# A change to a kernel

A Trainium2 kernel in raw Bass. Each change is traced through the code before it is run; then its result is given, and at the end why.

## The inputs

From the reference program:

~~~python
kernel_name = 'mk_conv_seq_d4_conv_nchw512_r2_6983b7'
~~~

The reference program's inputs, by name, type and shape:

~~~text
x: float32 [8, 256, 32, 32]
L0_conv_w_proj: float32 [256, 768]
L0_conv_b_proj: float32 [768]
L0_conv_w_out: float32 [256, 256]
L0_conv_b_out: float32 [256]
L1_conv_gn_w: float32 [256]
L1_conv_gn_b: float32 [256]
L1_conv_wq: float32 [256, 256]
L1_conv_bq: float32 [256]
L1_conv_wk: float32 [256, 256]
L1_conv_bk: float32 [256]
L1_conv_wv: float32 [256, 256]
L1_conv_bv: float32 [256]
L1_conv_wo: float32 [256, 256]
L1_conv_bo: float32 [256]
L2_conv_f_w: float32 [256, 256]
L2_conv_f_b: float32 [256]
L2_conv_g_w: float32 [256, 256]
L2_conv_g_b: float32 [256]
L2_conv_h_w: float32 [256, 256]
L2_conv_h_b: float32 [256]
L2_conv_o_w: float32 [256, 256]
L2_conv_o_b: float32 [256]
L3_conv_w_qk: float32 [256, 256]
L3_conv_b_qk: float32 [256]
L3_conv_w_v: float32 [256, 256]
L3_conv_b_v: float32 [256]
L3_conv_mix_weight: float32 [2, 32]
L3_conv_w_out: float32 [256, 256]
L3_conv_bn_weight: float32 [256]
L3_conv_bn_bias: float32 [256]
~~~

## The kernel

This version passes the check below. Parts that the changes do not touch are left out, as marked.

~~~python
from contextlib import ExitStack
import concourse.bass as bass
from concourse import mybir
F32 = mybir.dt.float32
F32R = mybir.dt.float32r
ALU = mybir.AluOpType
ACT = mybir.ActivationFunctionType
X = mybir.AxisListType.X
P = 128
B = 8
C = 256
N = 1024
CT = C // P
NT = N // P
HALF = N // 2
HEADS = 8
D = C // HEADS
G = P // D
NG = HEADS // G
IMAX = 96
NMAX = 2 * NT
K0 = IMAX + NMAX
HT = NT // 2
SEG = D // HT
UNITS = [(g, half) for g in range(NG) for half in range(2)]
# ... lines 26 to 29 left out
WIN = 16
POOLED = 16
N2 = POOLED * POOLED
def adder(g, half, jt, pair):
    if jt == 0 or jt >= SUMMED:
        return None
    if (g, half) == UNITS[-1]:
        return "pool" if pair == 0 and jt % 2 == 0 else "vector"
    return "pool" if pair == 0 or jt in POOL_BOTH else "vector"
def next_unit(g, half):
    k = UNITS.index((g, half)) + 1
    return UNITS[k] if k < len(UNITS) else None
def last_unit(g, half):
    k = UNITS.index((g, half))
# ... lines 44 to 55 stand in the diff
        for jt in range(NT):
            for pair in range(2):
                s += [("st0", *u, jt, pair)]
                s += [("s0", *rows_of(next_unit(*u), 2 * jt + pair))] if next_unit(*u) else []
                s += [("pv0", *u, 0)] if (jt, pair) == (1, 0) else []
            s += [("pv0", *u, jt - 1)] if jt > 1 else []
            s += [("ex0", *last_unit(*u))] if last_unit(*u) and jt == 1 else []
            s += [("out0", 0)] if u == UNITS[-1] and jt == 4 else []
        s += [("pv0", *u, NT - 1), ("m0", *next_unit(*u)), ("den0", *u)] if next_unit(*u) else (
            [("den0", *u), ("pv0", *u, NT - 1)])
    s += [("ex0", *UNITS[-1]), ("out0", 1)]
    for layer in (1, 2):
# ... lines 68 to 70 left out
        s += [("s", layer, it) for it in range(NT)] + [("v", layer, 1)]
# ... lines 72 to 79 left out
def scalar_steps():
    s = [("qk0_hi", t, g) for g in range(NG) for t in range(2)]
    s += [("v0_kept", k) for k in range(4)]
    for u in UNITS:
# ... lines 84 to 87 left out
    s += [("pv0_out", *UNITS[-1]), ("res_hi", *UNITS[-1])]
# ... lines 89 to 94 left out
            s += [("exp_hi", layer, n), ("exp", layer, n)]
            s += [("pv_out", layer, 0)] if n == NT // 2 else []
        s += [("feat_hi", layer + 1, 0, ct) for ct in range(CT)] + [("exp", layer, NT - 1), ("exp_hi", layer, NT - 1)]
        s += [("pv_out", layer, 1)] + ([("v_hi", 2, 0)] if layer == 1 else [])
        s += [("feat_hi", layer + 1, 1, ct) for ct in range(CT)]
    s += [("kt_exp", 0), ("x_hi", 0), ("x_hi", 1), ("kt_exp", 1), ("mix_exp",), ("smt_hi", 0), ("g_hi", 0), ("g_hi", 1)]
# ... lines 101 to 109 stand in the diff
            s += [("rec0", *last), ("rows0", *last)] if last and jt == 0 else []
            s += [("res", *last)] if last and jt == 2 else []
            for pair in range(2):
                s += [("max0", *rows_of(following, 2 * jt + pair))] if following else []
                s += [("add0", *u, jt - 1, pair)] if jt and adder(*u, jt - 1, pair) == "vector" else []
# ... lines 115 to 121 stand in the diff
    s += [("x1", 1, ct) for ct in range(CT)] + [("stat", 1, 1, ct) for ct in range(CT)]
    for layer in (1, 2):
        s += [("mv", layer, 0), ("mv", layer, 1)]
        s += [("gn_dev",), ("gn",)] if layer == 1 else []
        s += [("var", layer)]
        s += [("inv_std", layer), ("newton", layer, 0), ("newton", layer, 1), ("newton", layer, 2)]
# ... lines 128 to 133 left out
        s += [("max", layer, it) for it in range(NT)]
        s += [("neg_hi", layer), ("neg_copy", layer), ("neg_lo", layer), ("max_in", layer), ("v_lo", layer, 1)]
# ... lines 136 to 146 left out
    s += [("mv", 3, 0), ("mv", 3, 1), ("win_max", 1), ("kt_sub", 1), ("x_lo", 0), ("x_lo", 1), ("qv_in",)]
# ... lines 148 to 153 left out
def pool_steps():
    s = [("add0", *u, jt, pair) for u in UNITS for jt in range(NT) for pair in range(2)
# ... lines 156 to 158 left out
class Steps:
    def __init__(self, names):
        assert len(set(names)) == len(names)
        self.names, self.count, self.place = names, len(names), {n: k + 1 for k, n in enumerate(names)}
    def at(self, b, *name):
        return (b + 1) * self.count + self.place[name]
    def before(self, b, *name):
        return b * self.count + self.place[name]
    def start(self):
        self.todo = list(self.names)
    def one(self, *name):
        assert self.todo.pop(0) == name, name
        return 1
# ... lines 172 to 184 left out
def conv_seq_kernel(nc, x, L0_w_proj, L0_b_proj, L0_w_out, L0_b_out, L1_gn_w, L1_gn_b, L1_wq, L1_bq,
# ... lines 186 to 188 left out
    tensor, scalar, vector, gps = (Steps(f()) for f in (tensor_steps, scalar_steps, vector_steps, pool_steps))
# ... lines 190 to 193 left out
    def leaver(b, *name):
# ... lines 195 to 198 left out
        return engine, (steps.at if k >= SLOTS else steps.before)(b, *step)
    x_v = x.rearrange("b (t p) h w -> b p t (h w)", p=P)
    out_v = out.rearrange("b (t p) h w -> b p t (h w)", p=P)
    z_dram = nc.dram_tensor("z_scratch", (B, P, CT, N), F32, kind="Internal").ap()
    w3f_dram = nc.dram_tensor("w3f_scratch", (P, CT, 2 * C), F32, kind="Internal").ap()
    wo3_dram = nc.dram_tensor("wo3_scratch", (P, CT, C), F32, kind="Internal").ap()
    x3_dram = nc.dram_tensor("x3_scratch", (B, P, CT, N), F32, kind="Internal").ap()
    with ExitStack() as ctx:
        def sb(name, shape, dt=F32):
            return ctx.enter_context(nc.sbuf_tensor(name, shape, dt))
        def sem(name):
            return ctx.enter_context(nc.semaphore(name))
        def share(*uses):
            made = {}
            for use in uses[:-1]:
                with ExitStack() as short:
                    for name, shape, dt in use:
                        made[name] = short.enter_context(nc.sbuf_tensor(name, shape, dt))
            for name, shape, dt in uses[-1]:
                made[name] = sb(name, shape, dt)
            return made
        w0h = sb("w0h", [P, CT, 3, C], F32R)
        w0l = sb("w0l", [P, CT, 3, C], F32R)
        wo0h = sb("wo0h", [P, CT, C], F32R)
        wo0l = sb("wo0l", [P, CT, C], F32R)
        wqk = {(l, t, s): sb(f"w_{l}{t}{s}", [P, CT, C], F32R) for l in (1, 2) for t in "qkv" for s in "hl"}
        w3h = sb("w3h", [P, CT, C], F32R)
        w3l = sb("w3l", [P, CT, C], F32R)
        ident = sb("ident", [P, P])
        ones = sb("ones", [P, P])
        ones_r = sb("ones_r", [P, P], F32R)
        gn_avg = sb("gn_avg", [P, P])
        gn_rest = sb("gn_rest", [P, P])
        heads_mask = sb("heads_mask", [P, P])
        mix_own = sb("mix_own", [P, P])
        mix_other = sb("mix_other", [P, P])
        mixcol = sb("mixcol", [P, 2])
        mask8 = sb("mask8", [NMAX, NT])
        segment = sb("segment", [P, 2 * D - SEG])
        seg_own = sb("seg_own", [P, HT])
        cols = sb("cols", [P, 48])
# ... lines 240 to 251 stand in the diff
                       [("fin_split", [P, 2, CT, N], F32)], [("acc0", [P, 2, 2, N], F32)])
        xh, xl, acc0, fin_split = (shared[n] for n in ("xh", "xl", "acc0", "fin_split"))
        shared = share([("side_front", [P, 3 * N + HALF], F32), ("rows0", [P, HT, P], F32)],
                       [("fin_side", [P, 2, CT, N], F32)], [("side", [P, 2, CT, N], F32R)])
        side, rows0, fin_side = shared["side"], shared["rows0"], shared["fin_side"]
        shared = share([("stage", [P, 32 * C], F32)],
                       [("p0", [P, DEPTH, 2, N], F32)],
                       [("fin_qk", [P, 2, 2, CT, N], F32)],
                       [("qk_r", [P, 2, 2, CT, N], F32R)])
        stage, p0, qk_r, fin_qk = (shared[n] for n in ("stage", "p0", "qk_r", "fin_qk"))
        shared = share([("vh", [P, NT, C], F32R), ("vl", [P, NT, C], F32R), ("ph", [P, 2, N], F32R),
                        ("pl", [P, 2, N], F32R), ("p12", [P, 2, N], F32), ("tmp", [P, N], F32),
                        ("acc", [P, N], F32)],
                       [("kt", [P, NT, C], F32), ("zbuf", [P, CT, N], F32), ("qv", [P, 2, 2 * C], F32),
# ... lines 266 to 268 left out
                       [("before_fin", [P, 4 * N], F32), ("fin_rest", [P, 3, 2, CT, N], F32)],
                       [("stack", [P, 2, NG, G, N], F32R)])
        vh, vl, ph, pl, p12, tmp, acc = (shared[n] for n in ("vh", "vl", "ph", "pl", "p12", "tmp", "acc"))
        kt, zbuf, qv, xp, row_sum, mtm, gh, gl, w3f, wo3 = (
            shared[n] for n in ("kt", "zbuf", "qv", "xp", "row_sum", "mtm", "gh", "gl", "w3f", "wo3"))
        fin_rest, stack = shared["fin_rest"], shared["stack"]
        fin = [(v[:, 0], v[:, 1]) for v in (fin_side, fin_qk[:, 1], fin_split, fin_qk[:, 0],
                                            fin_rest[:, 0], fin_rest[:, 1], fin_rest[:, 2])]
        fin.append((zbuf[:], act[:]))
        FIN_ORDER = [B - 1, *range(B - 1)]
        tile = [ctx.enter_context(nc.psum_tensor(f"tile{k}", [P, N], F32)) for k in range(SLOTS)]
        pv = ctx.enter_context(nc.psum_tensor("pv", [P, N], F32))
        names = ["bq0", "bk0", "bv0", "bo0", "gnw", "gnb", "bq1", "bk1", "bv1", "bo1", "bq2", "bk2",
                 "bv2", "bo2", "b3", "bnw", "bnb", "bvo1", "bvo2", "scale", "shift", "bnscale", "bnshift"]
# ... lines 283 to 298 stand in the diff
        tensor_done = sem("tensor_done"); scalar_done = sem("scalar_done")
        vector_done = sem("vector_done"); pool_done = sem("pool_done")
        w3_kept = sem("w3_kept"); w3_back = sem("w3_back")
        x_loaded = sem("x_loaded"); act_loaded = sem("act_loaded")
        stacked = [[sem(f"stacked{g}{h}") for h in range(G)] for g in range(NG)]
        key_ones_in = sem("key_ones_in")
        x3_stored = sem("x3_stored"); z_stored = sem("z_stored")
        bn_in = [sem(f"bn_in{b}") for b in range(B - 1)]; bn_steps = sem("bn_steps"); bn_scaled = sem("bn_scaled")
        bn_added = sem("bn_added"); stored = sem("stored")
        NVEC = 3 * G + 14 + G + 2
# ... lines 309 to 312 left out
        def _(sp):
            sp.dma_start(stage[:, 0:3 * U].rearrange("p (t n) -> p t n", t=CT),
                         L0_w_proj.rearrange("(t p) n -> p t n", p=P)).then_inc(weights_in[0], 16)
            for k, w in enumerate((L0_w_out, L1_wq, L1_wk, L1_wo, L2_f_w, L2_g_w, L2_o_w, L3_w_qk,
                                   L3_w_v, L3_w_out, L1_wv, L2_h_w)):
                sp.dma_start(stage[:, (3 + k) * U:(4 + k) * U].rearrange("p (t n) -> p t n", t=CT),
                             w.rearrange("(t p) n -> p t n", p=P)).then_inc(weights_in[1 + k], 16)
            sp.dma_start(x_in[:], x_v[0]).then_inc(x_loaded, 16)
            hb = L0_b_proj.rearrange("(t h s d) -> s h d t", t=CT, h=G, s=3)
            for s, name in enumerate(("bq0", "bk0", "bv0")):
                for h in range(G):
                    sp.dma_start(col(name)[D * h:D * h + D, :], hb[s, h]).then_inc(vectors_in, 16)
            for name, v in (("bo0", L0_b_out), ("gnw", L1_gn_w), ("gnb", L1_gn_b), ("bq1", L1_bq),
                            ("bk1", L1_bk), ("bv1", L1_bv), ("bo1", L1_bo), ("bq2", L2_f_b), ("bk2", L2_g_b),
                            ("bv2", L2_h_b), ("bo2", L2_o_b), ("b3", L3_b_qk), ("bnw", L3_bn_w), ("bnb", L3_bn_b)):
                sp.dma_start(col(name), v.rearrange("(t p) -> p t", p=P)).then_inc(vectors_in, 16)
            for h in range(G):
                sp.dma_start(mixcol[D * h:D * h + D, :], L3_mix.rearrange("m d -> d m")).then_inc(vectors_in, 16)
            for k, v in enumerate((L3_b_qk, L3_b_v)):
                sp.dma_start(b3row[:, k * C:(k + 1) * C],
                             v.rearrange("(a n) -> a n", a=1).broadcast_to((P, C))).then_inc(vectors_in, 16)
            sp.wait_ge(setup_scalar, 19)
# ... lines 335 to 352 stand in the diff
                sp.dma_start(wo3[:], wo3_dram).then_inc(w3_back, 16)
                sp.dma_start(x_in[:], x_v[0 if last else b + 1]).then_inc(x_loaded, 16)
                if last:
# ... lines 356 to 361 stand in the diff
                batch(b, False)
            batch(B - 1, True)
            sp.wait_ge(x3_stored, 16 * (B - 1))
            sp.wait_ge(z_stored, 16 * (B - 1))
            for b, (z_in, x3_in) in enumerate(fin[:B - 1]):
                if b == 0:
                    sp.wait_ge(tensor_done, tensor.at(B - 1, "v", 2, 1))
                elif b == 1:
                    sp.wait_ge(tensor_done, tensor.at(B - 1, "st", 2, NT - 1))
                elif b == 2:
                    sp.wait_ge(vector_done, vector.at(B - 1, "x_lo", CT - 1))
                elif b == 3:
                    sp.wait_ge(tensor_done, tensor.at(B - 1, "z", CT - 1))
                sp.dma_start(z_in, z_dram[b]).then_inc(bn_in[b], 16)
                sp.dma_start(x3_in, x3_dram[b]).then_inc(bn_in[b], 16)
            for k, b in enumerate(FIN_ORDER):
                for ct in range(CT):
                    sp.wait_ge(bn_added, CT * k + ct + 1)
                    sp.dma_start(out_v[b][:, ct], fin[b][0][:, ct, :]).then_inc(stored, 16)
            sp.wait_ge(stored, 16 * CT * B)
        @block.gpsimd
        def _(pool):
# ... lines 384 to 391 left out
            note(pe.memset(ones[:], 1.0))
# ... lines 393 to 401 left out
            for m, w in ((gn_avg, 8), (heads_mask, D)):
# ... lines 403 to 409 left out
            pe.memset(win_r[:, 0:1], 1.0).then_inc(pool_done, gps.count)
            with pool.Fori(0, B) as b:
                gps.start()
                for u in UNITS:
                    for jt in range(1, SUMMED):
                        for pair in range(2):
# ... lines 416 to 420 left out
                            if jt > 1:
                                if adder(*u, jt - 1, pair) == "pool":
                                    pool.wait_ge(pool_done, gps.at(b, "add0", *u, jt - 1, pair))
# ... lines 424 to 426 left out
                            first = p0[:, 0, pair, :] if jt == 1 else total
                            pe.tensor_tensor(total, first, p0[:, jt % DEPTH, pair, :], ALU.add
                                             ).then_inc(pool_done, gps.one("add0", *u, jt, pair))
# ... lines 430 to 432 left out
                for k in range(10):
# ... lines 434 to 440 left out
                    if k:
                        pool.wait_ge(pool_done, gps.at(b, "pool", k - 1, CT - 1))
                    for ct in range(CT):
# ... lines 444 to 450 left out
                        pe.tensor_tensor(o, i0, i1, op).then_inc(pool_done, gps.one("pool", k, ct))
# ... lines 452 to 454 left out
                pe.tensor_tensor(w, w, win_r[:, 0:w4].rearrange("p (w a) -> p w a", a=1).broadcast_to((P, w4, WIN)),
                                 ALU.mult).then_inc(pool_done, gps.one("sm", 0))
                assert not gps.todo
        @block.scalar
        def _(act_e):
            sc = nc.scalar
            ID = ACT.Identity
            def tile_wait(b, *name):
                act_e.wait_ge(tensor_done, tensor.at(b, *name))
                return tile[slot(*name)][:]
# ... lines 465 to 473 left out
            sc.activation(ones_r[:], ones[:], ID).then_inc(setup_scalar, 1)
# ... lines 475 to 497 left out
            sc.activation(pairs[:, 46:47], ones[:, 0:1], ID).then_inc(scalar_done, scalar.count)
            with act_e.Fori(0, B) as b:
                scalar.start()
                def qk0_hi(t, g):
                    sc.activation(qk_r[:, t, 0, g, :], tile_wait(b, "qk0", t, g), ID, bias=col(("bq0", "bk0")[t], g)
                                  ).then_inc(scalar_done, scalar.one("qk0_hi", t, g))
# ... lines 504 to 506 left out
                act_e.wait_ge(vector_done, vector.before(b, "x_lo", 1))
                for k in range(4):
                    sc.activation(v0[:, 2 * k:2 * k + 2, :].rearrange("p t n -> p (t n)"), tile_wait(b, "v0", k)[:, 0:HALF],
                                  ID).then_inc(scalar_done, scalar.one("v0_kept", k))
                def summed(u, jt, pair):
                    if jt >= SUMMED:
                        act_e.wait_ge(tensor_done, tensor.at(b, "den0", *u))
                    elif adder(*u, max(jt, 1), pair) == "pool":
                        act_e.wait_ge(pool_done, gps.at(b, "add0", *u, max(jt, 1), pair))
                    else:
                        act_e.wait_ge(vector_done, vector.at(b, "add0", *u, max(jt, 1), pair))
                def exp0(u, jt, pair):
# ... lines 519 to 522 left out
                    sc.activation(p0[:, jt % DEPTH, pair, :], tile_wait(b, "st0", *u, jt, pair), ACT.Exp,
                                  scale=float(D) ** -0.5).then_inc(scalar_done, scalar.one("exp0", *u, jt, pair))
# ... lines 525 to 548 left out
                for layer in (1, 2):
# ... lines 550 to 557 left out
                    for t in range(2):
                        for ct in range(CT):
                            sc.activation(qk_r[:, t, 0, ct, :], tile_wait(b, "qk", layer, t, ct), ID,
                                          bias=col(f"b{'qk'[t]}{layer}", ct)
                                          ).then_inc(scalar_done, scalar.one("qk_hi", layer, t, ct))
                    def v_hi(l, k):
                        sc.activation(vh[:, 4 * k:4 * k + 4, :].rearrange("p t n -> p (t n)"),
                                      tile_wait(b, "v", l, k), ID).then_inc(scalar_done, scalar.one("v_hi", l, k))
# ... lines 566 to 575 left out
                    sc.activation(pairs[:, 46:47], ones[:, 0:1], ACT.Exp).then_inc(scalar_done, scalar.one("exp_table", layer))
# ... lines 577 to 582 left out
                    for n in range(NT):
# ... lines 584 to 589 left out
                        scores = tile_wait(b, "st", layer, n)
# ... lines 591 to 612 left out
                def smt_hi(ct):
                    sc.activation(qk_r[:, 0, 0, ct, :], tile_wait(b, "smt", ct), ID
# ... lines 615 to 617 left out
                gt = tile_wait(b, "g")
# ... lines 619 to 622 left out
                for ct in range(CT):
                    sc.activation(zbuf[:, ct, :], tile_wait(b, "z", ct), ID
# ... lines 625 to 637 left out
        def _(dve):
            ve = nc.vector
# ... lines 640 to 662 left out
            for m in range(2):
                for dst, src in ((mix_own, m), (mix_other, 1 - m)):
                    v = lambda w: w[:].rearrange("p (h m e) -> p m h e", h=G, m=2)[:, m]
                    TS(v(dst), v(heads_mask), mixcol[:, src:src + 1], None, ALU.mult).then_inc(setup_vector, 1)
            TT(gn_rest[:], ident[:], gn_avg[:], ALU.subtract).then_inc(setup_vector, 1)
            first_rows = ident[:].rearrange("p (h t e) -> p h t e", h=G, e=SEG)[:, :, :, 0]
            TT(seg_own[:], first_rows[:, 0], first_rows[:, 1], ALU.add).then_inc(setup_vector, 1)
            for h in range(2, G):
                dve.wait_ge(setup_vector, 20 + h)
                TT(seg_own[:], seg_own[:], first_rows[:, h], ALU.add).then_inc(setup_vector, 1)
            TT(mask8[:], ident[0:NMAX, 0:NT], ident[0:NMAX, NT:NMAX], ALU.add).then_inc(setup_vector, 1)
# ... lines 674 to 677 left out
            STT(b3_parts[:], tmp[:, 0:C], ident[:, D:D + 1], acc[:, 0:C], ALU.mult, ALU.add).then_inc(setup_vector, 1)
# ... lines 679 to 681 left out
            ve.memset(small[:], 0.0)
            ve.memset(pairs[:, 47:48], 1.0).then_inc(vector_done, vector.count)
            with dve.Fori(0, B) as b:
                vector.start()
                def own(*step):
                    dve.wait_ge(vector_done, vector.at(b, *step))
                def tile_wait(*name):
                    dve.wait_ge(tensor_done, tensor.at(b, *name))
                    return tile[slot(*name)]
                def scalar_wait(*step):
                    dve.wait_ge(scalar_done, scalar.at(b, *step))
                def qk0_lo(t, g):
# ... lines 694 to 706 stand in the diff
                    ve.tensor_copy(negmax[:, 0:heads, 0, ts], f(hi)).then_inc(vector_done, vector.one("neg_copy", *key))
                    STT(negmax[:, 0:heads, 1, ts], m3, -1.0, f(hi), ALU.mult, ALU.subtract
                        ).then_inc(vector_done, vector.one("neg_lo", *key))
                def spread(dst, src, ts):
                    n = ts.stop - ts.start
                    return TT(dst.rearrange("p (t n) -> p t n", t=n),
                              src.rearrange("p (a n) -> p a n", a=1).broadcast_to((NMAX, n, P)),
                              mask8[:, ts].rearrange("p (t a) -> p t a", a=1).broadcast_to((NMAX, n, P)), ALU.mult)
                def add0(u, jt, pair):
# ... lines 716 to 718 left out
                    if jt > 1:
                        if adder(*u, jt - 1, pair) == "vector":
                            own("add0", *u, jt - 1, pair)
                        else:
                            dve.wait_ge(pool_done, gps.at(b, "add0", *u, jt - 1, pair))
                    total = acc0[:, u[1], pair, :]
                    first = p0[:, 0, pair, :] if jt == 1 else total
                    TT(total, first, p0[:, jt % DEPTH, pair, :], ALU.add
# ... lines 727 to 733 stand in the diff
                               ).then_inc(vector_done, vector.one("max_rows", g, half, h))
                def inverse0(u):
                    den = tile_wait("den0", *u)
                    ve.reciprocal(rec0[:], den[:, 0:P]).then_inc(vector_done, vector.one("rec0", *u))
                    own("rec0", *u)
                    TT(rows0[:], rec0[:].rearrange("p (a n) -> p a n", a=1).broadcast_to((P, HT, P)),
                       seg_own[:].rearrange("p (t a) -> p t a", a=1).broadcast_to((P, HT, P)), ALU.mult
                       ).then_inc(vector_done, vector.one("rows0", *u))
                def normalise0(u):
                    scalar_wait("pv0_out", *u)
                    ex = tile_wait("ex0", *u)
# ... lines 745 to 751 left out
                def x1(k):
                    if k == 0:
                        dve.wait_ge(act_loaded, 16 * b + 16)
                    t = tile_wait("out0", k)
# ... lines 756 to 759 left out
                def statistics(layer, k):
                    for ct in range(CT):
                        ve.bn_stats(stats[:, ct, k, :], act[:, ct, k * HALF:(k + 1) * HALF]
                                    ).then_inc(vector_done, vector.one("stat", layer, k, ct))
                def aggregate(layer):
                    own("stat", layer, 1, CT - 1)
# ... lines 766 to 779 stand in the diff
                    last, following = last_unit(*u), next_unit(*u)
                    for jt in range(NT):
                        if last and jt == 0:
                            inverse0(last)
                        elif last and jt == 2:
                            normalise0(last)
                        for pair in range(2):
                            if following:
                                max0(*rows_of(following, 2 * jt + pair))
# ... lines 789 to 792 left out
                        if not following and jt == 5:
                            x1(0)
                    if following:
                        max_rows(*following)
                own("x1", 0, CT - 1)
                statistics(1, 0)
                inverse0(UNITS[-1])
                normalise0(UNITS[-1])
                res_lo(*UNITS[-1])
                x1(1)
                own("x1", 1, CT - 1)
                statistics(1, 1)
                for layer in (1, 2):
# ... lines 806 to 818 left out
                    own("mv", layer, 1)
                    if layer == 1:
                        t = tile_wait("gn")
                        ve.tensor_copy(gdev, t[:, 2:4]).then_inc(vector_done, vector.one("gn_dev"))
# ... lines 823 to 827 left out
                    else:
                        TS(veps, mv[:, :, 1], 1e-5, None, ALU.add).then_inc(vector_done, vector.one("var", 2))
                        mean = mv[:, :, 0]
                    scalar_wait("std", layer)
                    ve.reciprocal(y0, y2).then_inc(vector_done, vector.one("inv_std", layer))
                    own("inv_std", layer)
                    TT(y1, y0, y0, ALU.mult).then_inc(vector_done, vector.one("newton", layer, 0))
                    own("newton", layer, 0)
                    STT(y2, y1, -0.5, veps, ALU.mult, ALU.mult).then_inc(vector_done, vector.one("newton", layer, 1))
                    own("newton", layer, 1)
                    if layer == 1:
                        STT(inv_std, y2, 1.5, y0, ALU.add, ALU.mult).then_inc(vector_done, vector.one("newton", 1, 2))
                        own("newton", 1, 2)
                        TT(col("scale"), inv_std, col("gnw"), ALU.mult).then_inc(vector_done, vector.one("scale", 1))
                        own("scale", 1)
                        TT(mscale, mean, col("scale"), ALU.mult).then_inc(vector_done, vector.one("offset", 1))
                        own("offset", 1)
                        TT(col("shift"), col("gnb"), mscale, ALU.subtract).then_inc(vector_done, vector.one("shift", 1))
                    else:
                        STT(col("scale"), y2, 1.5, y0, ALU.add, ALU.mult).then_inc(vector_done, vector.one("newton", 2, 2))
                        own("newton", 2, 2)
                        STT(col("shift"), mean, -1.0, col("scale"), ALU.mult, ALU.mult
                            ).then_inc(vector_done, vector.one("shift", 2))
                    own("shift", layer)
                    for k in range(2):
                        s = slice(k * HALF, (k + 1) * HALF)
                        for ct in range(CT):
                            if k:
                                own("norm_lo", layer, 0, ct)
                            TS(tmp[:, ct * HALF:(ct + 1) * HALF], act[:, ct, s], col("scale", ct), col("shift", ct),
                               ALU.mult, ALU.add).then_inc(vector_done, vector.one("norm", layer, k, ct))
                        for ct in range(CT):
                            own("norm", layer, k, ct)
# ... lines 861 to 866 left out
                    for t in range(2):
                        for ct in range(CT):
                            scalar_wait("qk_hi", layer, t, ct)
                            STT(qk_r[:, t, 1, ct, :], tile[slot("qk", layer, t, ct)][:], col(f"b{'qk'[t]}{layer}", ct),
                                f(qk_r[:, t, 0, ct, :]), ALU.add, ALU.subtract
                                ).then_inc(vector_done, vector.one("qk_lo", layer, t, ct))
                    if layer == 1:
# ... lines 874 to 880 stand in the diff
                    spread(max_in[0:NMAX, :], t[0:NMAX, 0:P], slice(0, NT)).then_inc(vector_done, vector.one("max_in", layer))
                    v_lo(layer, 1)
                    def reciprocal(half):
                        den = tile_wait("den", layer, half)
                        ve.reciprocal(den[:, 0:HALF], den[:, 0:HALF]).then_inc(vector_done, vector.one("rec", layer, half))
                    def finish(half):
                        own("rec", layer, half)
                        scalar_wait("pv_out", layer, half)
                        r3 = raw[:].rearrange("p (t n) -> p t n", t=CT)
                        TT(r3, r3, tile[slot("den", layer, half)][:, 0:HALF].rearrange("p (a n) -> p a n", a=1).broadcast_to((P, CT, HALF)),
                           ALU.mult).then_inc(vector_done, vector.one("out", layer, half))
                        own("out", layer, half)
# ... lines 893 to 900 left out
                    def add(n):
                        if n % 4 > 1:
                            own("add", layer, n - 1)
                        elif n == 5:
                            dve.wait_ge(tensor_done, tensor.at(b, "den", layer, 0))
                        first = p12[:, 0, :] if n % 4 == 1 else acc[:]
                        scalar_wait("exp", layer, n)
                        TT(acc[:], first, p12[:, n % 2, :], ALU.add).then_inc(vector_done, vector.one("add", layer, n))
                    for n in range(NT - 1):
# ... lines 910 to 916 left out
                        if n == 3:
                            own("add", layer, 3)
                            TT(acc[:, 0:HALF], acc[:, 0:HALF], acc[:, HALF:], ALU.add
                               ).then_inc(vector_done, vector.one("fold", layer))
                    own("x", layer, 0, 1)
# ... lines 922 to 935 left out
                for k in range(2):
                    t = tile_wait("kt", k)
                    w, wm = kw[:, k * W4:(k + 1) * W4, :], win[:, k * W4:(k + 1) * W4]
                    w_in = t[:].rearrange("p (w e) -> p w e", e=WIN)
                    ve.tensor_reduce(wm, w_in, X, ALU.max).then_inc(vector_done, vector.one("win_max", k))
# ... lines 941 to 949 left out
                t = tile_wait("qv")
# ... lines 951 to 953 left out
                def windows(k):
# ... lines 955 to 957 left out
                    ve.tensor_reduce(ws, w, X, ALU.add).then_inc(vector_done, vector.one("win_sum", k))
                    own("win_sum", k)
                    ve.reciprocal(wr, ws).then_inc(vector_done, vector.one("win_rec", k))
# ... lines 961 to 964 left out
                t = tile_wait("mt")
# ... lines 966 to 970 left out
                t = tile_wait("g")
                ve.tensor_copy(logits_in, t[:, HALF:HALF + 4]).then_inc(vector_done, vector.one("mix", 0))
# ... lines 973 to 980 left out
                ve.reciprocal(mix_rec, mix_sum).then_inc(vector_done, vector.one("mix_rec"))
# ... lines 982 to 1026 left out
        def _(pe):
            mm = nc.tensor.matmul
            halves = [slice(0, HALF), slice(HALF, N)]
# ... lines 1030 to 1053 left out
            for k in range(2):
# ... lines 1055 to 1057 left out
                for ct in range(CT):
                    for et in range(CT):
                        ins = mm(tile[k][:, ct * C:(ct + 1) * C], wv[:, et, ct * P:(ct + 1) * P], wo[:, et, :],
                                 start=et == 0, stop=et == CT - 1)
                ins.then_inc(setup_tensor, 1)
            for k in range(2):
                wo = acc0[:, 0, k, 0:U].rearrange("p (t n) -> p t n", t=CT)
                for ot in range(CT):
                    for et in range(CT):
                        ins = mm(pv[:, 2 * k + ot:2 * k + ot + 1], wo[:, et, ot * P:(ot + 1) * P],
                                 col(f"bv{k + 1}", et), start=et == 0, stop=et == CT - 1)
            ins.then_inc(setup_tensor, 1)
            pe.wait_ge(scalar_done, scalar.count)
            pe.wait_ge(vector_done, vector.count)
            mm(tile[0][:, 0:P], ones[:], ident[:], start=True, stop=True).then_inc(tensor_done, tensor.count)
            with pe.Fori(0, B) as b:
                tensor.start()
                def scalar_wait(*step):
                    pe.wait_ge(scalar_done, scalar.at(b, *step))
                def vector_wait(*step):
                    pe.wait_ge(vector_done, vector.at(b, *step))
                def free(*name):
                    engine, count = leaver(b, *name)
                    pe.wait_ge(scalar_done if engine == "scalar" else vector_done, count)
                    return tile[slot(*name)]
                kts = range(CT)
                def qk0(t, g):
                    o = free("qk0", t, g)
                    for s in halves:
# ... lines 1087 to 1100 stand in the diff
                    for h in range(G):
                        ins = nc.tensor.transpose(o[0:NMAX, h * P:(h + 1) * P],
                                                  negmax[:, h].rearrange("p s t -> p (s t)"), ident[:])
                    ins.then_inc(tensor_done, tensor.one("m0", g, half))
                def st0(g, half, jt, pair):
                    if g == 0 and half == 0 and jt == 0 and pair == 0:
                        pe.wait_ge(key_ones_in, 16 * b + 16)
                    o = free("st0", g, half, jt, pair)
# ... lines 1109 to 1114 stand in the diff
                    ins.then_inc(tensor_done, tensor.one("st0", g, half, jt, pair))
                def pv0(g, half, jt, part):
                    if part == 0:
                        scalar_wait("exp0", g, half, jt, 1)
                        if jt == 0 and g == 1:
                            scalar_wait("pv0_out", 0, half)
                    whole = jt in (0, NT - 1)
                    first, n = (0, HALF) if whole else (part * HALF // 2, HALF // 2)
                    for h in range(G) if part == 0 or not whole else ():
                        i, o = (k * HALF + first for k in (h % 2, half))
                        ins = mm(pv[D * h:D * h + D, o:o + n], v0[:, jt, g * P + D * h:g * P + D * h + D],
# ... lines 1126 to 1128 left out
                def den0(g, half):
                    for pair in range(2):
                        if adder(g, half, SUMMED - 1, pair) == "pool":
                            pe.wait_ge(pool_done, gps.at(b, "add0", g, half, SUMMED - 1, pair))
                        else:
                            vector_wait("add0", g, half, SUMMED - 1, pair)
                    o = free("den0", g, half)
                    for jt in range(SUMMED - 1, NT):
# ... lines 1137 to 1139 left out
                        for t in range(HT):
                            seg = segment[:, D - SEG - SEG * t:2 * D - SEG - SEG * t]
                            for h in range(G):
                                i = (h % 2) * HALF + t * P
                                ins = mm(o[D * h:D * h + D, 0:P], seg, src[:, h // 2, i:i + P],
                                         start=t == 0 and jt == SUMMED - 1, stop=t == HT - 1 and jt == NT - 1)
                    ins.then_inc(tensor_done, tensor.one("den0", g, half))
                def ex0(g, half):
                    o = free("ex0", g, half)
                    vector_wait("rows0", g, half)
                    mm(o[:, 0:HALF], heads_mask[:], rows0[:], start=True, stop=True
                       ).then_inc(tensor_done, tensor.one("ex0", g, half))
                def out0(k):
                    o = free("out0", k)
                    for g, part_w, part in ((0, 0, 0), (0, 1, 0), (0, 0, 1), (1, 0, 0), (1, 1, 0), (1, 0, 1)):
# ... lines 1155 to 1157 left out
                            else:
                                vector_wait("res_lo", 1, k)
                        for ct in range(CT):
                            ins = mm(o[:, halves[ct]], (wo0h, wo0l)[part_w][:, g, ct * P:(ct + 1) * P],
                                     side[:, part, g, halves[k]], start=(g, part_w, part) == (0, 0, 0),
                                     stop=(g, part) == (1, 1))
# ... lines 1164 to 1172 stand in the diff
                        i = slice((2 * k + q) * P, (2 * k + q + 1) * P)
                        ins = three(o[:, q * C:(q + 1) * C], [[v[:, kt_, i] for kt_ in kts] for v in (xh, xl)],
# ... lines 1175 to 1182 stand in the diff
                    last, following = last_unit(*u), next_unit(*u)
                    for jt in range(NT):
                        for pair in range(2):
                            st0(*u, jt, pair)
                            if following:
                                s0(*rows_of(following, 2 * jt + pair))
# ... lines 1189 to 1192 left out
                        if not following and jt == 4:
                            out0(0)
                    if following:
                        pv0(*u, NT - 1, 0)
                        pv0(*u, NT - 1, 1)
                        m0(*following)
# ... lines 1199 to 1203 left out
                ex0(*UNITS[-1])
                out0(1)
                for layer in (1, 2):
                    if layer == 1:
                        vector_wait("mv", 1, 1)
                        o = free("gn")
                        mm(o[:, 0:2], gn_avg[:], mv[:, :, 0], start=True, stop=True)
                        mm(o[:, 2:4], gn_rest[:], mv[:, :, 0], start=True, stop=True)
                        mm(o[:, 4:6], gn_avg[:], mv[:, :, 1], start=True, stop=False
                           ).then_inc(tensor_done, tensor.one("gn"))
                        vector_wait("gn")
                        mm(o[:, 4:6], gn_avg[:], gsq, start=False, stop=True
                           ).then_inc(tensor_done, tensor.one("pv_groups"))
                    def v_tile(k):
# ... lines 1218 to 1221 left out
                        o = free("v", layer, k)
# ... lines 1223 to 1245 left out
                    for it in range(NT):
# ... lines 1247 to 1251 left out
                        ins.then_inc(tensor_done, tensor.one("s", layer, it))
                    def negated():
                        vector_wait("neg_lo", layer)
# ... lines 1255 to 1268 left out
                    def values(n):
# ... lines 1270 to 1276 left out
                        for q in range(2):
                            j = 2 * jp + q
                            for ct in range(CT):
                                ins = three(pv[:, halves[ct]], [[v[:, j, ct * P:(ct + 1) * P]] for v in (vh, vl)],
                                            [[p[:, n % 2, halves[q]]] for p in (ph, pl)],
                                            first=jp == 0 and q == 0, last=jp == 3 and q == 1)
# ... lines 1283 to 1318 left out
                pe.wait_ge(pool_done, gps.at(b, "pool", 9, CT - 1))
# ... lines 1320 to 1344 left out
                pe.wait_ge(pool_done, gps.at(b, "sm", 0))
# ... lines 1346 to 1387 left out
~~~

## The check

Each version is built for the chip and then run in the instruction-level simulator with its race detector on. The run must end, and the outputs must be finite and agree with the reference within bounds. A version can fail by a data race, a semaphore race, a deadlock, NaN or inf, wrong values, a read of memory that it has not written, or a refusal by the build. The simulator fills memory that was never written with NaN and refuses most reads of bytes that still belong to an earlier tile.

## Change 1, to the kernel above

~~~diff
--- before.py
+++ after.py
@@ -44,12 +44,16 @@
     return UNITS[k - 1] if k else None
 def rows_of(unit, k):
     g, half = unit
-    h, t = divmod(k, HT)
-    return g, h, HT * half + t
+    pair, k = divmod(k, G * HT // 2)
+    s, t = divmod(k, HT)
+    return g, pair, s, HT * half + t
+def part_rows(h, k):
+    return D * ((h % 2, 1 - h % 2, 2)[k])
+BETWEEN = {3: ("qk0", 0, 1), 6: ("qk0", 1, 1), 8: ("v0", 0), 10: ("v0", 1), 12: ("v0", 2), 14: ("v0", 3)}
 def tensor_steps():
-    s = [("qk0", t, g) for g in range(NG) for t in range(2)]
+    s = [("qk0", t, 0) for t in range(2)]
     for k in range(G * HT):
-        s += [("v0", k // 3 - 1)] if k in (3, 6, 9, 12) else []
+        s += [BETWEEN[k]] if k in BETWEEN else []
         s += [("s0", *rows_of(UNITS[0], k))]
     s += [("m0", 0, 0)]
     for u in UNITS:
@@ -101,9 +105,11 @@
     s += [("smt_hi", 1), ("z_kept", 0), ("z_kept", 1)]
     return s
 def vector_steps():
-    s = [("qk0_lo", t, g) for g in range(NG) for t in range(2)]
-    s += [("max0", *rows_of(UNITS[0], k)) for k in range(G * HT)]
-    s += [(n, 0, 0) for n in ("neg_hi", "neg_copy", "neg_lo")] + [("max_rows", 0, 0, h) for h in range(G)]
+    s = [("qk0_lo", t, 0) for t in range(2)]
+    for k in range(G * HT):
+        s += [("qk0_lo", *BETWEEN[k][1:])] if k in BETWEEN and BETWEEN[k][0] == "qk0" else []
+        s += [("max0", *rows_of(UNITS[0], k))]
+    s += [(n, 0, 0) for n in ("top0", "neg_hi", "neg_copy", "neg_lo")] + [("max_rows", 0, 0, h) for h in range(G)]
     for u in UNITS:
         last, following = last_unit(*u), next_unit(*u)
         for jt in range(NT):
@@ -115,7 +121,7 @@
             s += [("res_lo", *last)] if last and jt == 3 else []
             s += [("x1", 0, ct) for ct in range(CT)] if u == UNITS[-1] and jt == 5 else []
         if following:
-            s += [(n, *following) for n in ("neg_hi", "neg_copy", "neg_lo")]
+            s += [(n, *following) for n in ("top0", "neg_hi", "neg_copy", "neg_lo")]
             s += [("max_rows", *following, h) for h in range(G)]
     s += [("stat", 1, 0, ct) for ct in range(CT)]
     s += [(n, *UNITS[-1]) for n in ("rec0", "rows0", "res", "res_lo")]
@@ -240,12 +246,13 @@
         b3_parts = sb("b3_parts", [P, C], F32R)
         b3row = sb("b3row", [P, 2 * C])
         pool_w = sb("pool_w", [P, POOLED, POOLED])
-        small = sb("small", [P, 128])
+        small = sb("small", [P, 192])
         max_in = sb("max_in", [P, N], F32R)
         bn_rows = sb("bn_rows", [P, CT, 2 * B, 6])
         raw = sb("raw", [P, N])
-        rec0 = sb("rec0", [P, P])
         act = sb("act", [P, CT, N])
+        shared = share([("rec0", [P, P], F32)], [("win", [P, NT * C // WIN], F32)])
+        rec0, win = shared["rec0"], shared["win"]
         shared = share([("x_in", [P, CT, N], F32)], [("v0", [P, NT, C], F32)])
         x_in, v0 = shared["x_in"], shared["v0"]
         shared = share([("xh", [P, CT, N], F32R), ("xl", [P, CT, N], F32R)],
@@ -283,16 +290,16 @@
         def col(name, ct=None):
             k = 2 * names.index(name)
             return cols[:, k:k + 2] if ct is None else cols[:, k + ct:k + ct + 1]
-        maxima = small[:, 0:G * NT]
-        negmax = small[:, 32:32 + G * NMAX].rearrange("p (h s t) -> p h s t", h=G, s=2)
-        stats = small[:, 96:120].rearrange("p (t k s) -> p t k s", t=CT, k=2)
-        mv = small[:, 120:124].rearrange("p (t s) -> p t s", t=CT)
+        maxima = small[:, 0:64].rearrange("p (h t s) -> p h t s", h=G, s=2)
+        top = small[:, 64:96].rearrange("p (h t) -> p h t", h=G)
+        negmax = small[:, 96:160].rearrange("p (h s t) -> p h s t", h=G, s=2)
+        stats = small[:, 160:184].rearrange("p (t k s) -> p t k s", t=CT, k=2)
+        mv = small[:, 184:188].rearrange("p (t s) -> p t s", t=CT)
         mh = sb("mh", [P, G, NT], F32R)
         pairs = sb("pairs", [P, 48])
         gdev, gsq, veps, y0, y1, y2, inv_std, mscale = (pairs[:, 2 * k:2 * k + 2] for k in range(8))
         kbar, larger, mix_sum, mix_rec, mix_pi = (pairs[:, 22 + 2 * k:24 + 2 * k] for k in range(5))
         logits, mix_e, logits_in = pairs[:, 32:36], pairs[:, 36:40], pairs[:, 40:44]
-        win = sb("win", [P, NT * C // WIN])
         win_r = sb("win_r", [P, NT * C // WIN])
         weights_in = [sem(f"weights_in{k}") for k in range(13)]; vectors_in = sem("vectors_in"); consts_made = sem("consts_made")
         setup_tensor = sem("setup_tensor"); setup_scalar = sem("setup_scalar"); setup_vector = sem("setup_vector")
@@ -335,18 +342,21 @@
             sp.dma_start(w3f_dram, w3f[:]).then_inc(w3_kept, 16)
             sp.dma_start(wo3_dram, wo3[:]).then_inc(w3_kept, 16)
             sp.wait_ge(w3_kept, 32)
+            def key_ones():
+                sp.dma_start(stack[IMAX:K0, 1].rearrange("p g h (a n) -> p (g h a) n", n=P).bitcast(F32),
+                             ones[0:NMAX, :].rearrange("p (a n) -> p a n", a=1)
+                             .broadcast_to((NMAX, NG * G * N // P, P))).then_inc(key_ones_in, 16)
+            key_ones()
             def batch(b, last):
                 for g in range(NG):
                     sp.wait_ge(vector_done, vector.at(b, "qk0_lo", 1, g))
                     parts = qk_r[:].rearrange("p t s c n -> p (t s) c n")
                     for h in range(G):
                         for k, pair in enumerate((slice(0, 4, 2), slice(0, 4, 3), slice(1, 3))):
-                            sp.dma_start(stack[D * k:D * k + D, :, g, h, :].bitcast(F32),
+                            to = part_rows(h, k)
+                            sp.dma_start(stack[to:to + D, :, g, h, :].bitcast(F32),
                                          parts[D * h:D * h + D, pair, g, :].bitcast(F32)
                                          ).then_inc(stacked[g][h], 16)
-                sp.dma_start(stack[IMAX:K0, 1].rearrange("p g h (a n) -> p (g h a) n", n=P).bitcast(F32),
-                             ones[0:NMAX, :].rearrange("p (a n) -> p a n", a=1)
-                             .broadcast_to((NMAX, NG * G * N // P, P))).then_inc(key_ones_in, 16)
                 sp.dma_start(act[:], x_v[b]).then_inc(act_loaded, 16)
                 sp.wait_ge(tensor_done, tensor.at(b, "pv0", *UNITS[-1], NT - 1))
                 sp.dma_start(w3f[:], w3f_dram).then_inc(w3_back, 16)
@@ -356,6 +366,8 @@
                     return
                 sp.wait_ge(vector_done, vector.at(b, "x", 2, 1, 1))
                 sp.dma_start(x3_dram[b], act[:]).then_inc(x3_stored, 16)
+                sp.wait_ge(tensor_done, tensor.at(b, "g"))
+                key_ones()
                 sp.wait_ge(scalar_done, scalar.at(b, "z_kept", CT - 1))
                 sp.dma_start(z_dram[b], zbuf[:]).then_inc(z_stored, 16)
             with sp.Fori(0, B - 1) as b:
@@ -694,13 +706,13 @@
                     scalar_wait("qk0_hi", t, g)
                     STT(qk_r[:, t, 1, g, :], tile[slot("qk0", t, g)][:], col(("bq0", "bk0")[t], g),
                         f(qk_r[:, t, 0, g, :]), ALU.add, ALU.subtract).then_inc(vector_done, vector.one("qk0_lo", t, g))
-                def max0(g, h, it):
-                    t = tile_wait("s0", g, h, it)
-                    ve.tensor_reduce(maxima[:, h * NT + it:h * NT + it + 1], t[:], X, ALU.max
-                                     ).then_inc(vector_done, vector.one("max0", g, h, it))
+                def max0(g, pair, s, it):
+                    t = tile_wait("s0", g, pair, s, it)
+                    ve.tensor_reduce(maxima[:, 2 * pair:2 * pair + 2, it, s], t[:].rearrange("p (h n) -> p h n", h=2),
+                                     X, ALU.max).then_inc(vector_done, vector.one("max0", g, pair, s, it))
                 def negate(key, heads, ts, last):
                     own(*last)
-                    m3 = maxima[:, 0:heads * NT].rearrange("p (h t) -> p h t", h=heads)[:, :, ts]
+                    m3 = top[:, 0:heads, ts]
                     hi = mh[:, 0:heads, ts]
                     TS(hi, m3, -1.0, None, ALU.mult).then_inc(vector_done, vector.one("neg_hi", *key))
                     own("neg_hi", *key)
@@ -727,7 +739,10 @@
                        ).then_inc(vector_done, vector.one("add0", *u, jt, pair))
                 def max_rows(g, half):
                     ts = slice(half * HT, (half + 1) * HT)
-                    negate((g, half), G, ts, ("max0", *rows_of((g, half), G * HT - 1)))
+                    own("max0", *rows_of((g, half), G * HT - 1))
+                    TT(top[:, :, ts], maxima[:, :, ts, 0], maxima[:, :, ts, 1], ALU.max
+                       ).then_inc(vector_done, vector.one("top0", g, half))
+                    negate((g, half), G, ts, ("top0", g, half))
                     t = tile_wait("m0", g, half)
                     for h in range(G):
                         spread(stack[IMAX:K0, 0, g, h, half * HALF:(half + 1) * HALF], t[0:NMAX, h * P:(h + 1) * P], ts
@@ -766,14 +781,14 @@
                     ve.memset(pairs[:, 45:46], 0.0)
                     for ct in range(CT):
                         ve.bn_aggr(mv[:, ct, :], stats[:, ct]).then_inc(vector_done, vector.one("mv", layer, ct))
-                for g in range(NG):
-                    for t in range(2):
-                        if g == 0 and t == 1:
-                            dve.wait_ge(z_stored, 16 * b)
-                            dve.wait_ge(x3_stored, 16 * b)
-                            dve.wait_ge(pool_done, gps.before(b, "pool", 9, CT - 1))
-                        qk0_lo(t, g)
+                qk0_lo(0, 0)
+                dve.wait_ge(z_stored, 16 * b)
+                dve.wait_ge(x3_stored, 16 * b)
+                dve.wait_ge(pool_done, gps.before(b, "pool", 9, CT - 1))
+                qk0_lo(1, 0)
                 for k in range(G * HT):
+                    if k in BETWEEN and BETWEEN[k][0] == "qk0":
+                        qk0_lo(*BETWEEN[k][1:])
                     max0(*rows_of(UNITS[0], k))
                 max_rows(*UNITS[0])
                 for u in UNITS:
@@ -874,7 +889,7 @@
                         v_lo(1, 0)
                     for it in range(NT):
                         t = tile_wait("s", layer, it)
-                        ve.tensor_reduce(maxima[:, it:it + 1], t[:], X, ALU.max
+                        ve.tensor_reduce(top[:, 0, it:it + 1], t[:], X, ALU.max
                                          ).then_inc(vector_done, vector.one("max", layer, it))
                     negate((layer,), 1, slice(0, NT), ("max", layer, NT - 1))
                     t = tile_wait("m", layer)
@@ -1087,14 +1102,22 @@
                         ins = three(o[:, s], [[w[:, kt_, t, g * P:(g + 1) * P] for kt_ in kts] for w in (w0h, w0l)],
                                     [[v[:, kt_, s] for kt_ in kts] for v in (xh, xl)])
                     ins.then_inc(tensor_done, tensor.one("qk0", t, g))
-                def s0(g, h, it):
-                    if it == 0 or it == HT:
-                        pe.wait_ge(stacked[g][h], 48 * b + 48)
-                    o = free("s0", g, h, it)
-                    for s in halves:
-                        ins = mm(o[:, s], stack[0:IMAX, 0, g, h, it * P:(it + 1) * P], stack[0:IMAX, 1, g, h, s],
-                                 start=True, stop=True)
-                    ins.then_inc(tensor_done, tensor.one("s0", g, h, it))
+                def s0(g, pair, s, it):
+                    unit = (g, it // HT)
+                    if unit == UNITS[0] and pair == 0 and s == 0 and it == 0:
+                        scalar_wait("qk0_hi", 1, g)
+                    o = free("s0", g, pair, s, it)
+                    for k in range(2):
+                        h = 2 * pair + k
+                        if unit == UNITS[0]:
+                            q, kk = (qk_r[D * h:D * h + D, t, 0, g] for t in range(2))
+                        else:
+                            if s == 0 and it == HT * unit[1]:
+                                pe.wait_ge(stacked[g][h], 48 * b + 48)
+                            first = part_rows(h, 0)
+                            q, kk = (stack[first:first + D, t, g, h] for t in range(2))
+                        ins = mm(o[:, halves[k]], q[:, it * P:(it + 1) * P], kk[:, halves[s]], start=True, stop=True)
+                    ins.then_inc(tensor_done, tensor.one("s0", g, pair, s, it))
                 def m0(g, half):
                     vector_wait("neg_lo", g, half)
                     o = free("m0", g, half)
@@ -1109,6 +1132,8 @@
                     for k in range(2):
                         h = 2 * pair + k
                         if jt == 0:
+                            if (g, half) == UNITS[0]:
+                                pe.wait_ge(stacked[g][h], 48 * b + 48)
                             vector_wait("max_rows", g, half, h)
                         ins = mm(o[:, halves[k]], stack[0:K0, 1, g, h, jt * P:(jt + 1) * P],
                                  stack[0:K0, 0, g, h, halves[half]], start=True, stop=True)
@@ -1164,9 +1189,8 @@
                     ins.then_inc(tensor_done, tensor.one("out0", k))
                 pe.wait_ge(scalar_done, scalar.before(b, "x_hi", CT - 1))
                 pe.wait_ge(vector_done, vector.before(b, "x_lo", CT - 1))
-                for g in range(NG):
-                    for t in range(2):
-                        qk0(t, g)
+                for t in range(2):
+                    qk0(t, 0)
                 def v0_tile(k):
                     o = free("v0", k)
                     for q in range(2):
@@ -1175,8 +1199,8 @@
                                     [[w[:, kt_, 2, :] for kt_ in kts] for w in (w0h, w0l)])
                     ins.then_inc(tensor_done, tensor.one("v0", k))
                 for k in range(G * HT):
-                    if k in (3, 6, 9, 12):
-                        v0_tile(k // 3 - 1)
+                    if k in BETWEEN:
+                        {"qk0": qk0, "v0": v0_tile}[BETWEEN[k][0]](*BETWEEN[k][1:])
                     s0(*rows_of(UNITS[0], k))
                 m0(*UNITS[0])
                 for u in UNITS:
~~~

### Trace

**1. The hunks.**
- `rows_of`, `part_rows`, `BETWEEN`, `tensor_steps`: score steps become (g, pair, s, it); `qk0` of g=1 and the `v0` tiles move between them.
- `vector_steps`: `qk0_lo` is interleaved the same way, and `top0` is added.
- SBUF: `small` grows from 128 to 192 columns; `rec0` and `win` share bytes.
- Views: `maxima`, `top`, `negmax`, `stats` and `mv` are laid out again in `small`.
- SP: `key_ones()` moves to setup and to after `g` of each non-last batch; the stacking rows come from `part_rows`.
- Vector: `max0` reduces two heads, `top0` joins two key halves, and the layer maxima go to `top`.
- Tensor: `s0` contracts 32 rows, from `qk_r` for the first unit and from `stack` later; the first unit's `stacked` wait moves to `st0`.

**2. Step names and deadlock.** G=4, HT=4, so k runs 0..15. k=0 gives (g,0,0,4·half), k=7 gives pair 0, s=1, t=3, k=8 gives pair 1, s=0, t=0, and k=15 gives pair 1, s=1, t=3. All 16 names differ. Tensor issues qk0(0,0), qk0(1,0), s0 0-2, qk0(0,1), s0 3-5, qk0(1,1), s0 6-7, v0(0), and so on. Vector has `qk0_lo` at k=3 and k=6, before that k's `max0`. Scalar goes qk0_hi (0,0), (1,0), (0,1), (1,1), then `v0_kept`. With `tile` and `pv` at two banks each, at most three slots exist. Item 6 (s0 k=3) would wait for the leaver of item 3 (s0 k=1), which vector reaches first. No cycle appears. The slot table itself is left out, but it takes its order from the step lists.

**3. Is the shift still valid?** `s0` now multiplies only high parts. The maximum need not be exact, since the numerator and `den0` use the same exponentials. Head 1 puts part 0 at row 32 and part 1 at row 0, for queries and keys alike. The sum over the contracted rows is unchanged. `first = part_rows(h, 0)` finds the high rows at 0 or 32.

**4. Operands of `s0`.** For the first unit `qk_r[D*h:D*h+D, t, 0, g]` starts at 0, 32, 64 or 96, the positions that the Trainium skill's TensorE page names. Different row tiles of one tiling mode must not write one bank and quadrant at once, and k=0 writes `halves[0]` while k=1 writes `halves[1]`, which are separate 2 KiB banks. `scalar_wait("qk0_hi", 1, g)` covers both t, as (0,0) precedes (1,0) on scalar. For later units the wait falls at s=0, it=HT·half, each pair's first visit.

**5. The views in `small`.** 0:64 is 4×8×2, 64:96 is 4×8, 96:160 is 4×2×8, 160:184 is 24 and 184:188 is 4; all fit in 192. `max0` reduces [128,2,512] to [128,2]. `top0` waits for the last `max0` and `negate` for `top0`. The layers write `top[:, 0, it]`, and `negate` reads `top[:, 0:1, 0:8]`. These views close.

**6. `rec0` and `win`.** Both hold 128 floats. `rec0` is last read by `rows0`, on which `ex0` and then the layers depend; `win_max` comes after those. The next batch's `rec0` waits for `den0`. Space: `small` gains 256 bytes and the sharing saves 512.

**7. Does the moved `stacked` wait still protect `qk_r`?** `p0` shares bytes with `qk_r`. `exp0` at jt=0, pair=0 writes `p0[:, 0, 0]`, the bytes of `qk_r[:, 0, 0, 0]`, the high queries of g=0, on all 128 partitions. The stacking DMAs for h=2 and h=3 read partitions 64-127 of them. Before the change all four heads were awaited by `s0`, ahead of `st0`. Now st0(0,0,0,0) waits only for `stacked[0][0]` and `stacked[0][1]`; heads 2 and 3 are awaited at pair=1. The tensor wait alone no longer orders those DMAs before `exp0`. Lines 519 to 522 inside `exp0` are left out. They may wait for `stacked`, since g=1 needed protection too, but whether they cover g=0 is not shown. This one stays open.

**8. `key_ones` at setup: whose bytes?** It writes `stack[96:112, 1]`. `stack` is 64 KiB per partition, so index 1 covers 32-64 KiB. In the sibling use, `vh` is 0-8 KiB, `vl` 8-16, `ph` 16-24, `pl` 24-32, `p12` 32-40, `tmp` 40-44, `acc` 44-48. So the DMA overwrites `tmp` and `acc` on partitions 96-111. Vector setup reads both over all partitions: `STT(b3_parts[:], tmp[:, 0:C], ident[:, D:D + 1], acc[:, 0:C], ...)`.

**9. Is that read ordered before the DMA?** Ahead of `key_ones()` SP prints `sp.wait_ge(setup_scalar, 19)` and `sp.wait_ge(w3_kept, 32)`. The second counts SP's own stores to DRAM. Neither counts `setup_vector` or `vector_done`. The old DMA came after `vector.at(b, "qk0_lo", 1, g)`, which follows vector setup. An indirect order would need one of scalar's first 19 setup steps to wait for `b3_parts`, which stands near the end of vector setup. Scalar's lines 475-497 are left out; no printed line makes such a tie. On the printed waits, DMA write and vector read are unordered, and also the writes of `tmp` and `acc` before it.

**10. `key_ones` inside the loop.** Waiting for `g` frees `wo3` if `g` is its last reader. `gh` is written by `g_hi` after `g`. The offsets of `gh` and `gl` are in lines 266-268, left out, so their overlap cannot be settled. The count closes: batch b waits for 16b+16, setup gives 16 and each non-last batch adds 16. The DMA's source `ones` is complete, since scalar's `ones_r` reads it within setup.

**11. Other aliases.** `xh` and `xl` share bytes with `acc0`. The first `add0` needs an exponential of a later `st0`, and TensorE's matmuls complete in order per the Trainium skill's TensorE page, so the late `qk0` and `v0` reads are done. `v0` over `x_in` keeps the wait for the earlier `x_lo`.

**12. Weighing.** Names, shapes, banks and arithmetic hold. The setup `key_ones` ranks first: it lost its vector wait while its bytes include `tmp` and `acc`. Next comes `exp0` over high queries still being copied for heads 2 and 3. Each could be closed only by a wait in left-out lines. A data race is the likelier forecast, probably at setup.

Verdict before the run: it fails with a data race (chance of passing: 35 in 100).

### Result

The version failed with a data race.

~~~text
RaceCondition: Single-core race (core 0)
WRITE(tmp) without proper synchronization with prior op WRITE(stack) that updates key_ones_in to 16, but this WRITE only waited on key_ones_in >= 0. The prior op is SDMA packets on HWDGE queue of SP (qSPDynamicHW) engines 0,1,2,3,4,5,6,7,8,9,10,11,12,13,14,15 (#48 on engine 0).
Prior Instruction I-102 :  SP DMACopy wait:S[w3_kept]>=32 out=[dt.float32@stack_set+1581056:[[16384, 16], [128, 64], [1, 128]]] in=[dt.float32@ones_set:[[128, 16], [0, 64], [1, 128]]] queue=qSPDynamicHW mode=Copy oob_is_err=True cce_op=AluOpType.bypass single_packet=False ant_dge_precooked=False  update:S[key_ones_in]+=16
Current Instruction I-1590 : DVE TensorTensor wait:S[setup_scalar]>=22 out=[dt.float32@tmp_set:[[1024, 128], [1, 256]]] in=[dt.float32@b3row_set:[[512, 128], [1, 256]], dt.float32@b3_parts_set:[[256, 128], [1, 256]]] op=AluOpType.subtract  update:S[setup_vector]++1
~~~

## Trying a fix

Steps 8 and 9 found this: I-102 is the setup `key_ones()`, held only by `w3_kept` >= 32, and I-1590 is vector's setup write of `tmp`, whose own wait is `setup_scalar` >= 22. The DMA needs its old vector wait. Step 10's doubt about `gh` is open, so the early `key_ones()` moves behind `z_kept`.

~~~diff
--- before.py
+++ after.py
@@ -347,4 +347,5 @@
                              ones[0:NMAX, :].rearrange("p (a n) -> p a n", a=1)
                              .broadcast_to((NMAX, NG * G * N // P, P))).then_inc(key_ones_in, 16)
+            sp.wait_ge(vector_done, vector.at(0, "qk0_lo", 1, 0))
             key_ones()
             def batch(b, last):
@@ -367,8 +368,7 @@
                 sp.wait_ge(vector_done, vector.at(b, "x", 2, 1, 1))
                 sp.dma_start(x3_dram[b], act[:]).then_inc(x3_stored, 16)
-                sp.wait_ge(tensor_done, tensor.at(b, "g"))
-                key_ones()
                 sp.wait_ge(scalar_done, scalar.at(b, "z_kept", CT - 1))
                 sp.dma_start(z_dram[b], zbuf[:]).then_inc(z_stored, 16)
+                key_ones()
             with sp.Fori(0, B - 1) as b:
                 batch(b, False)
~~~

Vector reaches `qk0_lo` (1, 0) of batch 0 only after its whole setup, and nothing before that step needs the ones, so the wait closes the race without a cycle. The moved DMA follows the last `z` matmul, and the counts of `key_ones_in` stay 16 per batch. The open risk is step 7: `exp0` over high queries is safe only if left-out lines wait for later `stacked` counts, which is likely. Chance of passing: 72 in 100.

The patched version passed the check.

The run confirms that the setup race is gone; the patched version was not run on a chip. The patch cures the fault with more order than vector's scratch needs: vector setup already ends by posting `vector.count`. Whether left-out setup lines of other engines need more is not shown. It gives up overlap with batch 0's `qk0` steps and, in the loop, with `z`. That move was a guess at left-out lines, and no run tested it alone. The DMA was not held "only" by `w3_kept`: `sp.wait_ge(setup_scalar, 19)` also precedes it.

## Why change 1 failed

The rule behind the message is that a write overlapping a DMA's destination must be ordered, directly or through other waits, after that DMA (as by its increment) or before the DMA is issued. Before the change, `vector.at(b, "qk0_lo", 1, g)` held the DMA until vector setup was over.

A chip would be exposed too (not run). A DMA landing first has its key ones overwritten: 40 KiB is the start of `stack[96:112, 1, 0, 2]`, which `st0` reads in batch 0. A DMA landing between the write of `acc` and `STT(b3_parts[:], ...)` puts ones into `b3_parts` on partitions 96-111; ones in `tmp` there do no harm to it, since `ident[:, D:D + 1]` is zero on those partitions. The Trainium skill's DMA page says that a DMA's semaphore waits happen on the issuing sequencer before dispatch, so only what SP has waited for can hold this DMA back.

The trace in hindsight. Steps 8 and 9 decided it, and they hold. Step 8 quoted the read of `tmp`; the message names a write, which step 9 included. Step 7's doubt about `exp0` over the high queries of heads 2 and 3 rests on left-out lines. The patched version has that code unchanged and no race was reported, which settles it for the checker only. Step 10's doubt about `gh` and `gl` stays open: the patched version moved that DMA behind `z_kept`, so its pass says nothing of the earlier place. Step 8 missed one consequence: vector's later writes also destroy the key ones.

To carry over. When a one-time DMA fill is hoisted from a loop into setup, map its bytes onto every buffer sharing them, and check that it is still ordered, directly or through other waits, after each setup use of those bytes as scratch.
